# A change to a kernel

A Trainium2 kernel in raw Bass. Each change is traced through the code before it is run; then its result is given, and at the end why.

## The inputs

From the reference program:

~~~python
kernel_name = 'mk_adaln_d2_jaxref_r8_daa2c0'
~~~

The reference program's inputs, by name, type and shape:

~~~text
L0_attn_hidden_states: float32 [8, 512, 256]
L0_attn_w_qkv: float32 [256, 384]
L0_attn_k_pos: float32 [8, 16, 8]
L0_attn_v_pos: float32 [8, 16, 8]
L0_attn_k_cw1: float32 [128, 128]
L0_attn_k_cb1: float32 [128]
L0_attn_k_cw2: float32 [128, 8]
L0_attn_k_cb2: float32 [8]
L0_attn_v_cw1: float32 [128, 128]
L0_attn_v_cb1: float32 [128]
L0_attn_v_cw2: float32 [128, 8]
L0_attn_v_cb2: float32 [8]
L0_attn_mem_ck: float32 [8, 1, 8]
L0_attn_mem_cv: float32 [8, 1, 8]
L0_attn_w_gate: float32 [256, 96]
L0_attn_b_gate: float32 [96]
L0_attn_w_out: float32 [256, 256]
L0_ffn_gate_weight: float32 [32, 128, 256]
L0_ffn_up_weight: float32 [32, 128, 256]
L0_ffn_down_weight: float32 [32, 256, 128]
L0_ffn_topk_idx: int32 [2048, 4]
L0_ffn_topk_weight: float32 [2048, 4]
L0_c: float32 [8, 256]
L0_wmod: float32 [256, 1536]
L1_attn_c_attn_w: float32 [256, 768]
L1_attn_c_attn_b: float32 [768]
L1_attn_c_proj_w: float32 [256, 256]
L1_attn_c_proj_b: float32 [256]
L1_attn_cam_gate: float32 [128]
L1_attn_cam_w0: float32 [1]
L1_attn_cam_w1: float32 [1]
L1_ffn_ln_w: float32 [256]
L1_ffn_ff_ln_w: float32 [256]
L1_ffn_wq: float32 [256, 2048]
L1_ffn_wk: float32 [256, 512]
L1_ffn_wv: float32 [256, 512]
L1_ffn_wo: float32 [2048, 256]
L1_ffn_wg: float32 [256, 16]
L1_ffn_w1: float32 [16, 256, 256]
L1_ffn_w3: float32 [16, 256, 256]
L1_ffn_w2: float32 [16, 256, 256]
L1_c: float32 [8, 256]
L1_wmod: float32 [256, 1536]
~~~

## The kernel

This version passes the check below. Parts that the changes do not touch are left out, as marked.

~~~python
import math
from contextlib import ExitStack
import numpy as np
import concourse.bass as bass
from concourse import mybir
F32 = mybir.dt.float32
BF16 = mybir.dt.bfloat16
U32 = mybir.dt.uint32
I32 = mybir.dt.int32
ALU = mybir.AluOpType
ACT = mybir.ActivationFunctionType
AX = mybir.AxisListType.X
# ... lines 13 to 20 left out
        self.sem, self.n, self.total, self.values = sem, 0, 0, {}
    def tick(self, by=1):
        self.n += by
        return by
    def mark(self, step, by=1):
        self.n += by
        self.values[step] = self.n
        return by
    def at(self, step):
        return self.values[step] if step in self.values else 1
# ... lines 31 to 46 left out
    def wait_ge(self, sem, value):
        return self
    def then_inc(self, sem, by):
        return self
# ... lines 51 to 136 left out
def program(nc, D, out):
    with ExitStack() as top:
        def sem(n):
            return top.enter_context(nc.semaphore(n))
        def sig(n):
            return Signal(sem(n))
        def sbt(ctx, n, shape, dt=F32):
            return ctx.enter_context(nc.sbuf_tensor(n, shape, dt))
# ... lines 145 to 153 left out
        xout = out.rearrange("b (i p) d -> p (b i) d", p=128)
# ... lines 155 to 184 left out
        def dve_normalise(e, act, dve, b, X, dst, mb, rows=(0, 1, 2, 3)):
            if 0 in rows:
                e.wait_ge(act.sem, act.at(("root", b)))
# ... lines 188 to 194 left out
                                       ).then_inc(dve.sem, dve.mark(("norm", b)))
        def act_root(e, act, dve, b, kind="root", var="var"):
# ... lines 197 to 207 left out
            e.wait_ge(act.sem, act.at((name + "root", b)))
# ... lines 209 to 235 left out
        def phase_a(ctx, slots, owner):
# ... lines 237 to 270 left out
            hT = sb("hT", [128, 2, 512])
# ... lines 272 to 297 left out
            acc = sb("acc", [128, 2, 4, 256])
# ... lines 299 to 305 left out
            to = sb("to", [128, 128])
# ... lines 307 to 311 left out
            c_t, c_l, c_p, pool_ = sig("a_tokens"), sig("a_lists"), sig("a_project"), sig("a_pool")
            c_c, c_id, c_ch, c_z, c_m = sig("a_cond"), sig("a_ident"), sig("a_choices"), sig("a_zeros"), sig("a_modr")
            c_w = [sig(f"a_wmod{i}") for i in range(2)]
# ... lines 315 to 317 left out
            hot = acc[:, 1, :, :].rearrange("p i d -> p (i d)").bitcast(BF16).rearrange("p (c e) -> p c e", c=64)
# ... lines 319 to 331 left out
            c_x = [sig(f"a_x{i}") for i in range(3)]
# ... lines 333 to 354 left out
            def chained(n):
                _, b, i, hf, kind, _, _, _ = quads[n]
# ... lines 357 to 372 left out
            def steps(prepare, compressed, probe, shift, moved, score, times, fold, turn, project, close, after):
# ... lines 374 to 376 left out
                def multiply(n, s):
                    times(n)
                    _, b, i, _, kind, _, _, last = quads[n]
                    if last:
                        due.append((s + 1, fold, n))
                    if chained(n) % 4 == 3:
                        due.extend([(s + 2, turn, b, i), (s + 3, project, b, i)])
                        if i == 3:
                            due.append((s + 3, close, b))
                            if b < 4:
                                due.extend((s + 13 + k, after, b, k) for k in range(9))
                due, first, ended, ran, side = [], 0, 0, 0, Side(iter(()))
                for _ in both(prepare(0), compressed(0, 0)):
                    pass
                for s in range(quads[-1][0] + 5):
# ... lines 392 to 402 left out
                            work.insert(-1, (multiply, ended, s))
                            ended += 1
                        first += 1
# ... lines 406 to 412 stand in the diff
                    order = [(k / parts, side.piece) for k in range(parts)]
                    order += [((k + 0.5) / len(work), *w) for k, w in enumerate(work)]
                    beside = [w[0] for w in order if w[1] is multiply]
                    for k, w in enumerate(looks):
# ... lines 417 to 429 left out
            def idle(*a):
                return iter(())
            def sync(e):
                def load_x(b):
                    if b >= 3:
                        e.wait_ge(c_out.sem, c_out.at(("x", b - 3)))
                    e.dma_start(Xa[:, 4 * (b % 3):4 * (b % 3) + 4, :], xin[:, 4 * b:4 * b + 4, :]
# ... lines 437 to 443 stand in the diff
                    yield
                    yield
                    e.wait_ge(c_kv.sem, c_kv.at(("kv", b)))
# ... lines 447 to 509 left out
                def after(b, k):
                    if k == 0:
                        e.wait_ge(dve.sem, dve.at(("norm", b + 2)))
                        e.dma_start(mb2[:, b % 2, 0:2, :].rearrange("p c d -> p (c d)"),
                                    D["modr"][b:b + 1, 0, 768:1280].to_broadcast([128, 512])
                                    ).then_inc(c_b2.sem, c_b2.mark(("rows", b), 16))
                    elif k == 7:
                        e.wait_ge(dve.sem, dve.at(("norm", 8 + b)))
                        e.dma_start(D["brow"][512 * b:512 * b + 512, :].rearrange("(i p) d -> p i d", p=128),
                                    Xa[:, 4 * (b % 3):4 * (b % 3) + 4, :]).then_inc(c_b.sem, c_b.mark(("rows", b), 16))
                    elif k == 8 and b < 4:
                        e.wait_ge(c_b.sem, c_b.at(("rows", b)))
# ... lines 522 to 524 left out
                e.dma_start(wm[:, 0, :, :], D["wmod0"]).then_inc(c_w[0].sem, c_w[0].mark("w", 16))
                load_x(0)
                e.dma_start(ident[:], D["ident"]).then_inc(c_id.sem, c_id.mark("ident", 16))
                for t, n in ((wq, "wq0"), (rot, "rot0")):
                    e.dma_start(t[:], D[n]).then_inc(c_p.sem, c_p.mark("project", 16))
                e.dma_start(wm[:, 1, :, :], D["wmod1"]).then_inc(c_w[1].sem, c_w[1].mark("w", 16))
# ... lines 531 to 539 left out
                for x in range(4):
                    e.dma_start(K6[48:99, x % 2, x // 2, :, :], D["keyrows"][x // 2]
                                ).then_inc(c_in.sem, c_in.mark("all", 16))
                e.wait_ge(dve.sem, dve.at(("md", 1)))
                e.dma_start(D["modr"][:, 1, :], md[:, 1, :, :].rearrange("b r d -> b (r d)")
                            ).then_inc(c_m.sem, c_m.mark(("md", 1), 16))
                load_mod(e, c_mb[1], 1, ("mod", 1), 0, 0, 1)
                load_x(1)
                load_x(2)
                e.wait_ge(pool_.sem, pool_.at("zero"))
                steps(prepare, compressed, idle, idle, moved, idle, idle, idle, idle, idle, close, after)
            def tensor(e):
                def prepare(b):
                    def project(c0, n, free, step):
                        p, old = RM.take(*free)
                        vacate(e, old)
# ... lines 556 to 563 stand in the diff
                    e.wait_ge(dve.sem, dve.at(("hT", b, 0)))
                    e.wait_ge(act.sem, act.at(("hT", b, 1)))
                    if b == 0:
                        e.wait_ge(c_p.sem, c_p.at("project"))
                    project(512, 128, (dve, ("k", b)), ("k", b))
                    project(640, 64, (dve, ("ksw", b)), ("ksw", b))
                    yield
                    yield
                    for x in range(2):
                        project(128 * x, 128, (dve, ("q", b, x)), ("q", b, x))
                        project(256 + 128 * x, 128, (dve, ("qsw", b, x)), ("qsw", b, x))
# ... lines 575 to 578 left out
                    for s in range(7):
                        at = 128 * s if s < 4 else 128 * s - 448
                        for k in range(2):
                            e.matmul(p[:, 64 * s:64 * s + 64], hT[:, k, at:at + 128], wq[:, k, 576:640],
                                     start=(k == 0), stop=(k == 1)).then_inc(pe.sem, pe.mark(("v9", b)))
                    yield
                    if b == 0:
                        e.wait_ge(c_in.sem, c_in.at("all"))
# ... lines 587 to 679 left out
                def probe(b, u, kind, gs):
# ... lines 681 to 701 left out
                                     start=False, stop=True).then_inc(pe.sem, pe.mark(("top", b, u, kind, gs[0])))
                        return
                    rows, n = (96, 128) if kind else (80, 128 * i + 128)
# ... lines 705 to 711 left out
                             ).then_inc(pe.sem, pe.mark(("top", b, u, kind, gs[0])))
# ... lines 713 to 720 left out
                def score(n, q4):
                    _, b, i, hf, kind, kt, first, last = quads[n]
                    hh, y = 4 * hf + q4, b % 2
                    rows = (83, 99)[kind]
# ... lines 725 to 746 left out
                def times(n):
                    _, b, i, hf, kind, kt, first, last = quads[n]
# ... lines 749 to 771 left out
                def turn(b, i):
                    p, old = RP.take(act, ("oT", b, i))
                    vacate(e, old)
                    e.wait_ge(dve.sem, dve.at(("acc", 4 * (4 * b + i) + 3)))
# ... lines 776 to 778 left out
                def project(b, i):
# ... lines 780 to 785 left out
                def modulation(layer):
                    if layer == 0:
                        e.wait_ge(act.sem, act.at("silu"))
                    e.wait_ge(c_w[layer].sem, c_w[layer].at("w"))
# ... lines 790 to 795 left out
                def running():
# ... lines 797 to 799 left out
                    for c in range(4):
                        e.matmul(PS[:, 4 + c, :], below, flat[:, 512 * c:512 * c + 512], start=True, stop=False)
                        four = hot[:, 16 * c:16 * c + 16, :].rearrange("p (g j) e -> p g j e", j=4)
# ... lines 803 to 815 left out
                steps(prepare, compressed, probe, idle, moved, score, times, fold, turn, project, idle, idle)
            def scalar(e):
                def prepare(b):
# ... lines 819 to 826 stand in the diff
                    yield
                    yield
                    for x in range(2):
# ... lines 830 to 833 left out
                    if b == 0:
                        e.wait_ge(pool_.sem, pool_.at("zero"))
# ... lines 836 to 846 left out
                    if b == 0:
                        e.wait_ge(c_in.sem, c_in.at("all"))
# ... lines 849 to 858 left out
                def compressed(b, i):
# ... lines 860 to 873 left out
                    e.wait_ge(pool_.sem, pool_.at(("im2", b, i)))
# ... lines 875 to 909 left out
                def after(b, k):
# ... lines 911 to 918 left out
                e.dma_start(ti.rearrange("p (i k) -> p i k", k=4), D["tidx"].rearrange("(i p) k -> p i k", p=128)
                            ).then_inc(c_ch.sem, c_ch.mark("all", 16))
# ... lines 921 to 929 left out
            def vector(e):
# ... lines 931 to 954 left out
                def prepare(b):
                    y = b % 2
                    mb = mb2[:, y, :, :]
                    e.wait_ge(c_x[b % 3].sem, c_x[b % 3].at(("x", b)))
# ... lines 959 to 968 left out
                    e.wait_ge(c_mb[y].sem, c_mb[y].at(("mod", b)))
                    for k in range(4):
                        dve_normalise(e, act, dve, b, X, h, mb, (k,))
                        if k < 3:
# ... lines 973 to 980 stand in the diff
                    yield
                    yield
                    p = RM.of(("k", b))
                    if b:
                        e.wait_ge(c_kr.sem, c_kr.at(("kr", b - 1)))
                    if b == 0:
                        e.wait_ge(c_p.sem, c_p.at("project"))
# ... lines 988 to 1021 left out
                    if b == 0:
                        places()
                        e.wait_ge(c_in.sem, c_in.at("all"))
# ... lines 1025 to 1067 left out
                    e.tensor_reduce(z4[:, 0, :], cs[:], AX, ALU.max).then_inc(dve.sem, dve.mark(("top", b, i)))
# ... lines 1069 to 1133 left out
                    e.wait_ge(pe.sem, pe.at(("top", b, u, kind, gs[0])))
# ... lines 1135 to 1137 left out
                                    ).then_inc(dve.sem, dve.mark(("top", b, u, kind, gs[0])))
# ... lines 1139 to 1143 left out
                def fold(n):
                    _, b, i, hf, kind, _, _, _ = quads[n]
# ... lines 1146 to 1159 left out
                    e.tensor_tensor(av, av, tv, ALU.add).then_inc(dve.sem, dve.mark(("acc", c)))
                def after(b, k):
# ... lines 1162 to 1179 left out
                            e.wait_ge(c_b2.sem, c_b2.at(("rows", b)))
                        dve_normalise(e, act, dve, 8 + b, lambda g: X(g - 32), Xa[:, 4 * (b % 3):4 * (b % 3) + 4, :],
                                      mb2[:, b % 2, :, :], (k - 3,))
                def project(b, i):
# ... lines 1184 to 1187 left out
                    e.wait_ge(c_ch.sem, c_ch.at("all"))
# ... lines 1189 to 1192 left out
                                    ).then_inc(dve.sem, dve.mark("hot"))
# ... lines 1194 to 1248 left out
                def places():
# ... lines 1250 to 1255 left out
                    e.tensor_tensor(early, early, hot, ALU.mult).then_inc(dve.sem, dve.tick())
# ... lines 1257 to 1292 left out
                steps(prepare, compressed, probe, shift, idle, idle, idle, fold, idle, project, idle, after)
            def pool(e):
                e.memset(v9[:], 1.0).then_inc(pool_.sem, pool_.tick())
                chain(e, pool_)
                e.memset(qsp[64:128, :, 2, :], 0.0).then_inc(pool_.sem, pool_.mark("zero"))
                e.dma_start(tok[:], D["tok"]).then_inc(c_t.sem, c_t.mark("tok", 16))
# ... lines 1299 to 1305 stand in the diff
                    yield
                    e.wait_ge(dve.sem, dve.at(("top", b, i)))
                    e.tensor_tensor(cs[:], cs[:], z4[:, 0, :].unsqueeze(2).to_broadcast([128, 32, 33]), ALU.subtract
                                    ).then_inc(pool_.sem, pool_.tick())
                    yield
                    e.wait_ge(dve.sem, dve.at(("imtop", b, i)))
                    e.tensor_tensor(im2[:], im[:], z4[:, 1, 0:8].unsqueeze(2).to_broadcast([128, 8, 33]), ALU.subtract
                                    ).then_inc(pool_.sem, pool_.mark(("im2", b, i)))
                    for _ in range(8):
                        yield
                def times(n):
                    if n == 0:
                        e.wait_ge(dve.sem, dve.at("slots"))
                    if n % 3 == 0 and n < 192:
                        c = n // 3
                        e.wait_ge(act.sem, act.at(("exp", 3 * c, 3)))
                        e.indirect_dma_start(D["list"], bass.IndirectOffsetOnAxis(slots[:, c:c + 1], 0),
# ... lines 1323 to 1327 left out
        def phase_bc(ctx, slots, owner, first):
            def sb(n, shape, dt=F32):
                return sbt(ctx, "bc_" + n, shape, dt)
            T = 48
            lnw, wk, wv, wq, y0, h0, hT0, W = first
            order = (4, 5, 6, 7, 0, 1, 2, 3)
            Xs = sb("X", [128, 32, 256])
# ... lines 1335 to 1338 left out
            ids = sb("ids", [128, T, 2], U32)
# ... lines 1340 to 1350 left out
            mc = sb("mod", [128, 3, 3, 256])
            h = sb("h", [128, 4, 256])
            hT = sb("hT", [128, 2, 512])
# ... lines 1354 to 1363 left out
            tw = W[:, 12032:12096].rearrange("p (g k) -> p g k", k=4)
            gb = hT0[:, 1, :, :].rearrange("p k (a d) -> p (k a) d", d=256)
            sums = y0[:, 1, :, :]
            pe, dve, act = sig("bc_tensor"), sig("bc_vector"), sig("bc_scalar")
            c_in, c_i, c_w = sig("bc_inputs"), sig("bc_ids"), sig("bc_gates")
            c_out = sig("bc_out")
            c_f, c_fw = sig("bc_first"), sig("bc_firstw")
            c_x = [sig(f"bc_x{i}") for i in range(6)]
# ... lines 1372 to 1378 left out
            def X(g):
                return Xs[:, g, :]
            def steps(front, main, tile, begin):
                for _ in front(0):
                    pass
                ahead, mains, t = iter(()), [], 0
# ... lines 1385 to 1401 stand in the diff
                def mod(n):
                    e.dma_start(mc[:, n % 3, :, :].rearrange("p c d -> p (c d)"),
                                D["modr"][order[n]:order[n] + 1, 1, 0:768].to_broadcast([128, 768])
                                ).then_inc(c_mc[n % 3].sem, c_mc[n % 3].mark(n, 16))
                def rows(b):
                    e.dma_start(Xs[:, 4 * b:4 * b + 4, :], xout[:, 4 * b:4 * b + 4, :]
                                ).then_inc(c_x[b].sem, c_x[b].mark("x", 16))
# ... lines 1409 to 1415 left out
                def main(n):
                    for _ in range(22):
# ... lines 1418 to 1420 left out
                    e.dma_start(xout[:, 4 * b:4 * b + 4, :], Xs[:, 4 * b:4 * b + 4, :]).then_inc(c_out.sem, c_out.tick(16))
                    if n + 3 < 8:
                        mod(n + 3)
                    yield
                def begin(k):
                    if k == -11:
                        e.dma_start(lnw[:], D["lnw"]).then_inc(c_f.sem, c_f.tick(16))
                        e.dma_start(mb2[:, 0, :, :].rearrange("p c d -> p (c d)"),
                                    D["modr"][0:1, 1, 768:1536].to_broadcast([128, 768])
                                    ).then_inc(c_f.sem, c_f.mark("norms", 16))
                    elif k == -1:
                        for w, n in ((wk, "wk1"), (wq, "wq1"), (wv, "wv1")):
                            e.dma_start(w[:], D[n]).then_inc(c_fw.sem, c_fw.tick(16))
# ... lines 1434 to 1448 stand in the diff
                e.dma_start(ba[:], D["ba1"]).then_inc(c_in.sem, c_in.tick(16))
                e.dma_start(bv[:], D["bv1"].to_broadcast([128, 256])).then_inc(c_in.sem, c_in.tick(16))
                e.dma_start(lw[:, 0:1], D["cw0"]).then_inc(c_in.sem, c_in.tick(16))
                e.dma_start(lw[:, 1:2], D["cw1c"]).then_inc(c_in.sem, c_in.tick(16))
# ... lines 1453 to 1467 stand in the diff
                for t in range(T):
                    if t >= 4:
                        e.wait_ge(pe.sem, pe.at(("xT", t - 4)))
                    for a in range(2):
                        e.indirect_dma_start(xg[:, t % 4, a, :], None, D["brow"],
                                             bass.IndirectOffsetOnAxis(ids[:, t, a:a + 1], 0)
# ... lines 1474 to 1476 left out
                for b in range(4):
                    if b >= 2:
                        e.wait_ge(dve.sem, dve.at(("gathered", b - 2)))
                    for i in range(4):
                        for k in range(4):
                            c = 16 * b + 4 * i + k
                            e.indirect_dma_start(yg[:, b % 2, i, k, :], None, D["yrow"],
                                                 bass.IndirectOffsetOnAxis(slots[:, c:c + 1], 0)
                                                 ).then_inc(c_y[b].sem, c_y[b].mark("rows", 16))
            def tensor(e):
                def main(n):
                    y = n % 2
                    if n == 0:
                        e.wait_ge(c_in.sem, c_in.at("all"))
                    pe_columns(e, pe, dve, act, R, "hT", (dve, ("norm", n)), h, n)
                    yield
                    e.wait_ge(dve.sem, dve.at(("hT", n, 0)))
                    e.wait_ge(act.sem, act.at(("hT", n, 1)))
# ... lines 1495 to 1648 left out
                        e.wait_ge(dve.sem, dve.at(("top", n, kind, i)))
# ... lines 1650 to 1688 left out
                            e.wait_ge(c_w.sem, c_w.at("all"))
                        e.wait_ge(c_x[b].sem, c_x[b].at("x"))
                        e.wait_ge(c_y[b].sem, c_y[b].at("rows"))
# ... lines 1692 to 1720 left out
                        e.wait_ge(pe.sem, pe.at(("hT", n - 1, 1)))
# ... lines 1722 to 1730 left out
                        e.wait_ge(c_in.sem, c_in.at("all"))
# ... lines 1732 to 1805 left out
                                        ).then_inc(dve.sem, dve.mark(("top", n, kind, i)))
# ... lines 1807 to 1844 left out
                            e.wait_ge(act.sem, act.at(("hroot", 99)))
# ... lines 1846 to 1876 left out
        def phase_d(ctx, slots, owner, tally, ti, tt, first):
# ... lines 1878 to 1889 left out
            HT = sb("HT", [128, 2, 512])
            tr_ = W[:, 9216:11264].rearrange("p (s w t) -> p s w t", s=2, w=2)
            rr = W[:, 11264:12288].rearrange("p (s t) -> p s t", s=2)
            q = W[:, 12288:16384].rearrange("p (a c f t) -> p a c f t", a=2, c=2, f=2)
            kd = W[:, 16384:20480].rearrange("p (c g t) -> p c g t", c=2, g=4)
# ... lines 1895 to 1900 left out
            lg = sb("lg", [128, 4, 16])
            top = sb("top", [128, 4, 8])
            topi = sb("topi", [128, 4, 8], U32)
            topf = owner[:, 64:80].bitcast(F32).rearrange("p (i k) -> p i k", k=4)
            ge = owner[:, 80:96].bitcast(F32).rearrange("p (i k) -> p i k", k=4)
# ... lines 1906 to 1908 left out
            hot = owner[:, 32:64].bitcast(BF16).rearrange("p (i e) -> p i e", e=16)
# ... lines 1910 to 1919 left out
            pe, dve, act, pool_ = sig("d_tensor"), sig("d_vector"), sig("d_scalar"), sig("d_pool")
            c_r, c_wo = sig("d_rope"), sig("d_wo")
            c_in, c_b, c_n, c_x, c_o = sig("d_inputs"), sig("d_table"), sig("d_new"), sig("d_x"), sig("d_out")
            c_mb = [sig(f"d_mod{i}") for i in range(2)]
            c_q = [sig(f"d_q{i}") for i in range(4)]
            c_k = [sig(f"d_k{i}") for i in range(2)]
# ... lines 1926 to 1940 left out
                c = place[g, js[0]] % 12
                return tf[:, c:c + len(js), :].rearrange("p k (x q) -> p k x q", x=4)[:, :, :, 64 * u:64 * u + 64]
            projects = []
# ... lines 1944 to 1964 stand in the diff
                for m in sorted(ahead):
                    before(*ahead[m], 0)
                for n, key in projects:
                    if n < 0:
                        project(*key)
                for n in range(9 * N):
                    if n >= 13 and n % 4 == 1 and (n - 13) // 4 < 2 * N:
                        collect((n - 13) // 4)
                    if n < 8 * N:
                        for n_, key in projects:
                            if n_ == n:
                                project(*key)
                        scores(n)
                    if n >= 6 and n % 2 == 0 and (n - 6) // 2 < 4 * N:
                        turn((n - 6) // 2, 1)
                    if n >= 5 and n % 2 and (n - 5) // 2 < 4 * N:
                        turn((n - 5) // 2, 0)
                    if n < 8 * N:
                        spread(n)
                    if n >= 10 and n % 4 == 2 and (n - 10) // 4 < 2 * N:
                        times((n - 10) // 4)
                    if n >= 12 and n % 4 == 0 and (n - 12) // 4 < 2 * N:
                        out_proj((n - 12) // 4)
                    for b in (n // N - 1, n // N):
                        if 0 <= b < 8 and n - 64 * (b + 1) in late:
                            after(*late[n - 64 * (b + 1)], b)
                    if n < 7 * N and n % N in ahead:
                        before(*ahead[n % N], n // N + 1)
            def idle(*a):
                return iter(())
            def sync(e):
                def before(piece, k, b):
                    if piece != "x":
                        return
                    if b >= 2:
                        e.wait_ge(c_o.sem, c_o.at(("x", b - 2)))
                        e.wait_ge(dve.sem, dve.at(("lg", b - 2)))
                    if b == 0:
# ... lines 2003 to 2005 left out
                        e.dma_start(tok[:], D["tok"]).then_inc(c_in.sem, c_in.mark("all", 16))
                        e.dma_start(wo[:], D["wo1"]).then_inc(c_wo.sem, c_wo.mark("wo", 16))
                        return
                    e.dma_start(xb[:], xout[:, 4 * b:4 * b + 4, :]).then_inc(c_x.sem, c_x.mark(("x", b), 16))
# ... lines 2010 to 2013 left out
                def after(piece, k, b):
# ... lines 2015 to 2017 left out
                    elif piece == "x2":
                        if b < 7:
                            e.wait_ge(dve.sem, dve.at(("norm", b + 1)))
                        else:
                            e.wait_ge(c_o.sem, c_o.at(("x", b - 1)))
                        e.dma_start(xb[:], xout[:, 4 * b:4 * b + 4, :]).then_inc(c_x.sem, c_x.mark(("x2", b), 16))
# ... lines 2024 to 2030 left out
                    elif piece == "lg":
                        e.wait_ge(dve.sem, dve.at(("xa", b)))
                        e.dma_start(xout[:, 4 * b:4 * b + 4, :], xb[:]).then_inc(c_o.sem, c_o.mark(("x", b), 16))
                def project(kind, a, c):
                    if kind == "v":
                        return
                    e.wait_ge(pool_.sem, pool_.at((kind, a, c)))
                    for g in range(4):
                        for s in range(2):
                            if kind == "q":
                                r, sem_ = 64 * (g % 2) + 32 * s, c_q[a % 2 * 2 + c]
# ... lines 2042 to 2052 stand in the diff
                    for k in range(2):
                        p, old = TX.take(act, (name, b, k))
                        vacate(e, old)
                        for i in range(4):
# ... lines 2057 to 2059 left out
                def before(piece, k, b):
                    if piece == "hT" and b:
                        columns("hT", h, ("h", b), b)
                def after(piece, k, b):
                    if piece == "HT":
                        columns("HT", h, ("h2", b), b)
                    elif piece == "lg":
                        p, old = TX.take(dve, ("lg", b))
                        vacate(e, old)
                        e.wait_ge(act.sem, act.at(("HT", b)))
                        for i in range(4):
                            for k in range(2):
                                e.matmul(p[:, 16 * i:16 * i + 16], HT[:, k, 128 * i:128 * i + 128], wg[:, k, :],
                                         start=(k == 0), stop=(k == 1)).then_inc(pe.sem, pe.mark(("lg", b)))
                    elif piece == "rank":
                        p, old = TX.take(dve, ("rank", b))
                        vacate(e, old)
                        e.wait_ge(dve.sem, dve.at(("hot", b)))
# ... lines 2078 to 2082 left out
                        for i in range(4):
                            e.matmul(p[:, 64:80], onesb[:], hot[:, i, :], start=(i == 0), stop=(i == 3)
                                     ).then_inc(pe.sem, pe.mark(("rank", b)))
                def project(kind, a, c):
                    b = a // 4 if kind == "q" else a
                    if b:
                        e.wait_ge(act.sem, act.at(("hT", b)))
# ... lines 2090 to 2103 left out
                def scores(n):
# ... lines 2105 to 2108 left out
                    if i == 0 and f == 0:
                        sem_ = c_q[a % 2 * 2 + hh]
                        e.wait_ge(sem_.sem, sem_.at(("q", a, hh)))
                        if hp % 2 == 0 and hh == 0:
                            e.wait_ge(c_k[hp // 2].sem, c_k[hp // 2].at(("k", b, hp // 2)))
                    for r in range(2):
                        rows = slice(64 * r, 64 * r + 64)
# ... lines 2116 to 2118 left out
                def turn(g, part):
                    js = pair(g, part)
                    if js:
# ... lines 2122 to 2126 left out
                        if part == 0:
                            e.wait_ge(pool_.sem, pool_.at(("p", 2 * g + 1)))
# ... lines 2129 to 2138 left out
                def times(J):
                    b, hp, i, _, _ = unit(4 * J)
# ... lines 2141 to 2152 left out
                def out_proj(J):
                    b, hp, i, _, _ = unit(4 * J)
                    p, old = TX.take(dve, ("y", J))
                    vacate(e, old)
                    if J == 0:
                        e.wait_ge(c_in.sem, c_in.at("all"))
# ... lines 2159 to 2166 left out
            def scalar(e):
                def before(piece, k, b):
# ... lines 2169 to 2172 left out
                    elif piece == "hroot":
                        act_root(e, act, dve, b, "hroot", "hvar")
                    elif piece == "hT":
                        for k in range(2):
                            e.wait_ge(pe.sem, pe.at(("hT", b, k)))
                            e.activation(hT2[:, b % 2, k, :], TX.of(("hT", b, k)), ACT.Copy
                                         ).then_inc(act.sem, act.mark(("hT", b, k)))
                        act.mark(("hT", b), 0)
                def after(piece, k, b):
                    if piece == "h2root":
                        act_root(e, act, dve, b, "h2root", "h2var")
                    elif piece == "HT":
                        for k in range(2):
                            e.wait_ge(pe.sem, pe.at(("HT", b, k)))
                            e.activation(HT[:, k, :], TX.of(("HT", b, k)), ACT.Copy
                                         ).then_inc(act.sem, act.mark(("HT", b, k)))
                        act.mark(("HT", b), 0)
                    elif piece == "ge":
# ... lines 2191 to 2196 stand in the diff
                            e.activation(vt[:, a % 2, 2 * c + s, :], TX.of((kind, a, c, s)), ACT.Copy
                                         ).then_inc(act.sem, act.mark((kind, a, c, s)))
                        act.mark((kind, a, c), 0)
# ... lines 2200 to 2224 left out
            def vector(e):
# ... lines 2226 to 2238 left out
                def rms_rows(name, b, k, w):
                    y = y2[:, b % 2, :, :]
                    if k == 0:
                        e.wait_ge(act.sem, act.at((name + "root", b)))
# ... lines 2243 to 2247 left out
                def before(piece, k, b):
# ... lines 2249 to 2251 left out
                    if piece == "stats":
                        if k == 0:
                            e.wait_ge(c_x.sem, c_x.at(("x", b)))
# ... lines 2255 to 2260 left out
                    elif piece == "norm":
                        if k == 0:
                            e.wait_ge(c_mb[b % 2].sem, c_mb[b % 2].at(("mod", b)))
# ... lines 2264 to 2269 left out
                    elif piece == "h":
                        if k == 0:
                            if b >= 2:
                                e.wait_ge(pe.sem, pe.at(("HT", b - 2)))
                                e.wait_ge(c_p[b % 2].sem, c_p[b % 2].at(("row", b - 2)))
                        rms_rows("h", b, k, lnw[:, 0, :])
                def after(piece, k, b):
# ... lines 2277 to 2283 left out
                            e.wait_ge(pe.sem, pe.at(("hT", b + 1)))
# ... lines 2285 to 2294 left out
                        e.tensor_tensor(xb[:], xb[:], y, ALU.add).then_inc(dve.sem, dve.mark(("xa", b)))
                    elif piece == "lg":
                        e.wait_ge(pe.sem, pe.at(("lg", b)))
                        e.tensor_copy(lg[:].rearrange("p i e -> p (i e)"), TX.of(("lg", b))[:, 0:64]
                                      ).then_inc(dve.sem, dve.mark(("lg", b)))
# ... lines 2300 to 2307 left out
                                        ).then_inc(dve.sem, dve.mark(("ge", b)))
# ... lines 2309 to 2317 left out
                                        ).then_inc(dve.sem, dve.mark(("hot", b)))
                    elif piece == "rank":
                        p = TX.of(("rank", b))
                        e.wait_ge(pe.sem, pe.at(("rank", b)))
# ... lines 2322 to 2326 left out
                                        ).then_inc(dve.sem, dve.mark(("rank", b)))
                    elif piece == "gates":
                        e.wait_ge(act.sem, act.at(("ge", b)))
# ... lines 2330 to 2390 left out
                def project(kind, a, c):
# ... lines 2392 to 2396 left out
                    if key in previous:
                        e.wait_ge(pool_.sem, pool_.at(previous[key]))
# ... lines 2399 to 2403 left out
                def scores(n):
                    b, hp, i, hh, f = unit(n)
                    nk = 128 * i + 128
                    if n == 0:
                        e.wait_ge(c_in.sem, c_in.at("all"))
# ... lines 2409 to 2430 left out
                def collect(J):
                    b, _, i, _, _ = unit(4 * J)
# ... lines 2433 to 2438 left out
            def pool(e):
                def after(piece, j, b):
                    if piece == "meta":
                        if j == 0:
                            e.wait_ge(dve.sem, dve.at(("pos", b)))
                            e.wait_ge(c_n.sem, c_n.at("new"))
                        for m in (2 * j, 2 * j + 1):
                            e.indirect_dma_start(D["xrow"], bass.IndirectOffsetOnAxis(pos[:, b % 2, m:m + 1], 0),
                                                 h[:, m // 4, :], None
                                                 ).then_inc(c_p[b % 2].sem, c_p[b % 2].mark(("row", b), 16))
                def project(kind, a, c):
# ... lines 2450 to 2452 left out
                    if key in previous:
                        kind_, a_, c_ = previous[key]
                        sem_ = c_q[a_ % 2 * 2 + c_] if kind_ == "q" else c_k[c_]
                        e.wait_ge(sem_.sem, sem_.at(previous[key]))
                    e.wait_ge(dve.sem, dve.at(key))
                    e.tensor_tensor(rr[:, 0, :], tr_[:, 0, 0, :], tr_[:, 1, 1, :], ALU.subtract
                                    ).then_inc(pool_.sem, pool_.tick())
                    e.tensor_tensor(rr[:, 1, :], tr_[:, 0, 1, :], tr_[:, 1, 0, :], ALU.add
                                    ).then_inc(pool_.sem, pool_.mark(key))
                def scores(n):
                    if n:
# ... lines 2464 to 2477 stand in the diff
                                    zr[:, n % 7, :].unsqueeze(2).to_broadcast([128, 2, nk]), ALU.mult
                                    ).then_inc(pool_.sem, pool_.mark(("p", n)))
                steps(idle, after, project, scores, idle, idle, idle, idle, idle)
            return ((tensor, vector, scalar, pool, sync),
                    (pe, dve, act, pool_, c_in, c_r, c_wo, c_b, c_n, c_x, c_o, *c_mb, *c_q, *c_k, *c_p), (S, TX))
        def phase_e(ctx, ti, tt, W):
            def sb(n, shape, dt=F32):
                return sbt(ctx, "e_" + n, shape, dt)
            T = 72
            Xs = sb("X", [128, 32, 256])
            place = sb("place", [128, 1])
            kept = sb("kept", [128, 144])
            to = sb("to", [128, 8, 2], U32)
# ... lines 2491 to 2501 left out
            c_gb, c_x = sig("e_gate"), sig("e_x")
# ... lines 2503 to 2515 left out
            def sync(e):
                def rows(t):
                    if t >= 4:
                        e.wait_ge(pe.sem, pe.at(("xT", t - 4)))
                        e.wait_ge(dve.sem, dve.at(("gates", t - 4)))
                    for a in range(2):
                        k = 2 * t + a
                        row = e.value_load(ti[0:1, 0, k:k + 1], min_val=0, max_val=17 * 4096 - 128)
                        e.dma_start(xg[:, t % 4, a, :], D["xrow"][bass.ds(row, 128), :]
                                    ).then_inc(c_g[t % 4].sem, c_g[t % 4].mark(("rows", t), 16))
                def later(b):
                    e.dma_start(Xs[:, 4 * b:4 * b + 4, :], xout[:, 4 * b:4 * b + 4, :]
                                ).then_inc(c_x.sem, c_x.mark("x", 16))
                    e.dma_start(GB[:, b, :], D["modr"][b:b + 1, 1, 1280:1536].to_broadcast([128, 256])
                                ).then_inc(c_gb.sem, c_gb.mark("all", 16))
                rows(0)
                e.dma_start(place[:], D["place"]).then_inc(c_in.sem, c_in.mark("all", 16))
# ... lines 2533 to 2558 left out
            def tensor(e):
                def turn(t):
                    p, old = RT.take(act, ("xT", t))
                    vacate(e, old)
                    e.wait_ge(c_g[t % 4].sem, c_g[t % 4].at(("rows", t)))
# ... lines 2564 to 2628 left out
            def vector(e):
                def gates(t):
                    if t == 0:
                        e.wait_ge(c_in.sem, c_in.at("all"))
# ... lines 2633 to 2637 left out
                    e.wait_ge(c_g[t % 4].sem, c_g[t % 4].at(("rows", t)))
# ... lines 2639 to 2657 left out
                def gate(t):
# ... lines 2659 to 2689 left out
                e.wait_ge(c_gb.sem, c_gb.at("all"))
# ... lines 2691 to 2709 left out
        W = sbt(top, "W", [128, 24576])
# ... lines 2711 to 2782 left out
def kernel(**inputs):
# ... lines 2784 to 2787 left out
    for name, a in layouts({k: np.asarray(v) for k, v in inputs.items()}).items():
        arrays["in_" + name] = a
        aps[name] = nc.dram_tensor("in_" + name, a.shape, mybir.dt.from_np(a.dtype), kind="ExternalInput").ap()
    aps["kvs"] = nc.dram_tensor("kvs", (128, 512), F32, kind="Internal").ap()
    aps["list"] = nc.dram_tensor("list", (96 * 128, 1), U32, kind="Internal").ap()
    aps["brow"] = nc.dram_tensor("brow", (2048, 256), F32, kind="Internal").ap()
    aps["yrow"] = nc.dram_tensor("yrow", (96 * 128, 256), F32, kind="Internal").ap()
    aps["scr"] = nc.dram_tensor("scr", (3, 128, 3, 512), BF16, kind="Internal").ap()
    aps["xrow"] = nc.dram_tensor("xrow", (17 * 4096, 265), F32, kind="Internal").ap()
    aps["modr"] = nc.dram_tensor("modr", (8, 2, 1536), F32, kind="Internal").ap()
    for i in range(2):
        aps[f"acc{i}"] = nc.dram_tensor(f"acc{i}", (4352, 256), F32, kind="Internal").ap()
# ... lines 2800 to 2803 left out
~~~

## The check

Each version is built for the chip and then run in the instruction-level simulator with its race detector on. The run must end, and the outputs must be finite and agree with the reference within bounds. A version can fail by a data race, a semaphore race, a deadlock, NaN or inf, wrong values, a read of memory that it has not written, or a refusal by the build. The simulator fills memory that was never written with NaN and refuses most reads of bytes that still belong to an earlier tile. The race detector takes semaphore waits and drains, with what follows from them, as order. Queue order serves between TensorE's matmuls and transposes, except in the row-tile case below; on another engine it does not order a compute instruction's write after an earlier compute instruction's read, whatever the distance. It also counts as data races, when nothing orders them, two engines on one PSUM bank and 32-partition quadrant, reads included; two matmuls from different row tiles of one tiling mode into one bank and quadrant; and two Pool instructions in which different Q7 cores both read or both write the same 16 partitions, the cores being counted from each operand's start partition. A wait on an engine's compute instruction covers its earlier compute instructions. Most reads of SBUF or PSUM bytes last written under another tensor's name are refused, padding included.

## Change 1, to the kernel above

~~~diff
--- before.py
+++ after.py
@@ -406,7 +406,7 @@
                     if not work and ended < first:
                         work = [(multiply, ended, s)]
                         ended += 1
-                    want = (2.2 * (u + 1) if u < 15 else 33 + 32 * (u - 14) / 15) if b < 8 else 0
+                    want = (2.2 * (u + 1) if u < 15 else 33 + 30 * (u - 14) / 15) if b < 8 else 0
                     parts = math.ceil(max(want - ran, 0))
                     ran += parts
                     looks = [(probe, b, u, *look) for look in probes(u // 8)] if b < 8 else []
@@ -437,7 +437,7 @@
                                 ).then_inc(c_x[b % 3].sem, c_x[b % 3].mark(("x", b), 16))
                 def prepare(b):
                     y = b % 2
-                    for _ in range(10):
+                    for _ in range(8):
                         yield
                     e.wait_ge(dve.sem, dve.at(("kv", b)))
                     e.dma_start(D["kvs"], kv[:]).then_inc(c_kv.sem, c_kv.mark(("kv", b), 16))
@@ -556,8 +556,10 @@
                         for k in range(2):
                             e.matmul(p[0:n, :], wq[:, k, c0:c0 + n], hT[:, k, :], start=(k == 0), stop=(k == 1)
                                      ).then_inc(pe.sem, pe.mark(step))
-                    for _ in range(6):
-                        yield
+                    yield
+                    yield
+                    yield
+                    yield
                     pe_columns(e, pe, dve, act, RM, "hT", (dve, ("norm", b)), h, b)
                     yield
                     yield
@@ -819,8 +821,10 @@
                     y = b % 2
                     yield
                     act_root(e, act, dve, b)
-                    for _ in range(6):
-                        yield
+                    yield
+                    yield
+                    yield
+                    yield
                     act_columns(e, pe, act, RM, "hT", hT, 0, b)
                     yield
                     yield
@@ -973,8 +977,9 @@
                             yield 1
                     if b == 0:
                         gates(1)
-                    for _ in range(5):
-                        yield
+                    yield
+                    yield
+                    yield
                     dve_columns(e, pe, dve, RM, "hT", hT, 0, b)
                     if b == 0:
                         starts()
@@ -1299,7 +1304,7 @@
                 e.dma_start(D["list"], D["list0"]).then_inc(c_t.sem, c_t.mark("tok", 16))
                 e.wait_ge(c_t.sem, c_t.at("tok"))
                 def prepare(b):
-                    for _ in range(21):
+                    for _ in range(19):
                         yield
                 def compressed(b, i):
                     yield
@@ -1385,17 +1390,17 @@
                 for s in range(94):
                     if s % 10 == 0 and s < 80:
                         mains.append(main(s // 10))
-                    if s % 10 == 4 and s < 70:
+                    if s % 10 == 3 and s < 70:
                         ahead = front(s // 10 + 1)
                     if s >= 66:
                         begin(s - 77)
-                    next(ahead, None)
                     for pieces in (mains[-3:-1], mains[-1:]):
                         if t < T + 2:
                             tile(t)
                             t += 1
                         for m in pieces:
                             next(m, None)
+                    next(ahead, None)
             def idle(*a):
                 return iter(())
             def sync(e):
@@ -1434,15 +1439,27 @@
                 def tile(t):
                     if t + 3 < T:
                         weights(t + 3)
+                    if t == 0:
+                        e.dma_start(Xs[:, 20:32, :], xout[:, 20:32, :]).then_inc(c_x[5].sem, c_x[5].mark("x", 16))
+                        mod(1)
+                        mod(2)
+                    elif 8 <= t < 12:
+                        rows(t - 8)
+                    elif t == 12:
+                        e.dma_start(tw[:], D["tw"].rearrange("(i p) k -> p i k", p=128)).then_inc(c_w.sem, c_w.tick(16))
+                    elif 13 <= t < 17:
+                        a = t - 13
+                        e.dma_start(gb[:, a, :], D["modr"][a:a + 1, 0, 1280:1536].to_broadcast([128, 256])
+                                    ).then_inc(c_w.sem, c_w.mark("all", 16))
                     if t >= 2:
                         e.wait_ge(dve.sem, dve.at(("out", t - 2)))
                         e.dma_start(D["yrow"][256 * t - 512:256 * t - 256, :].rearrange("(p a) d -> p (a d)", a=2),
                                     ob[:, (t - 2) % 3, :, :].rearrange("p a d -> p (a d)")
                                     ).then_inc(c_o[(t - 2) % 3].sem, c_o[(t - 2) % 3].mark(t - 2, 16))
+                e.dma_start(ids[:], D["list"].rearrange("(t p a) c -> p t (a c)", p=128, a=2)
+                            ).then_inc(c_i.sem, c_i.mark("ids", 16))
                 e.dma_start(Xs[:, 16:20, :], xout[:, 16:20, :]).then_inc(c_x[4].sem, c_x[4].mark("x", 16))
                 mod(0)
-                e.dma_start(ids[:], D["list"].rearrange("(t p a) c -> p t (a c)", p=128, a=2)
-                            ).then_inc(c_i.sem, c_i.mark("ids", 16))
                 for t in range(3):
                     weights(t)
                 e.dma_start(wa[:], D["wa1"]).then_inc(c_in.sem, c_in.tick(16))
@@ -1453,15 +1470,6 @@
                 e.dma_start(bp[:], D["bp1"].to_broadcast([128, 256])).then_inc(c_in.sem, c_in.tick(16))
                 e.dma_start(cg[:], D["cg1"]).then_inc(c_in.sem, c_in.tick(16))
                 e.dma_start(wp[:], D["wp1"]).then_inc(c_in.sem, c_in.mark("all", 16))
-                mod(1)
-                mod(2)
-                e.dma_start(Xs[:, 20:32, :], xout[:, 20:32, :]).then_inc(c_x[5].sem, c_x[5].mark("x", 16))
-                for b in range(4):
-                    rows(b)
-                e.dma_start(tw[:], D["tw"].rearrange("(i p) k -> p i k", p=128)).then_inc(c_w.sem, c_w.tick(16))
-                for a in range(4):
-                    e.dma_start(gb[:, a, :], D["modr"][a:a + 1, 0, 1280:1536].to_broadcast([128, 256])
-                                ).then_inc(c_w.sem, c_w.mark("all", 16))
                 steps(idle, main, tile, begin)
             def pool(e):
                 e.wait_ge(c_i.sem, c_i.at("ids"))
@@ -1944,21 +1952,21 @@
             for b in range(-1, 8):
                 n = 64 * b + 1
                 if b >= 0:
-                    projects += [(n, ("v", b, 1)), (n + 12, ("k", b, 1))]
+                    projects += [(n if b else -9, ("v", b, 1)), (n + 12, ("k", b, 1))]
                     projects += [(n + 16 * hp + 4 + 4 * hh, ("q", 4 * b + hp + 1, hh)) for hp in range(3)
                                  for hh in range(2)]
                 if b < 7:
                     projects += [(n + 44, ("k", b + 1, 0)), (n + 52, ("q", 4 * b + 4, 0)), (n + 56, ("q", 4 * b + 4, 1)),
-                                 (n + 60 if b >= 0 else 1, ("v", b + 1, 0))]
+                                 (n + 60 if b >= 0 else -10, ("v", b + 1, 0))]
             projects.sort()
             turned = [key for n, key in projects if key[0] != "v"]
             previous = dict(zip(turned[1:], turned))
-            ahead = {24: ("x", 0), 28: ("stats", 0), 29: ("stats", 1), 30: ("root", 0), 31: ("norm", 0),
-                     32: ("norm", 1), 33: ("norm", 2), 34: ("norm", 3), 35: ("hstats", 0), 36: ("hstats", 1),
-                     38: ("hroot", 0), 39: ("h", 0), 40: ("h", 1), 41: ("hT", 0)}
+            ahead = {22: ("x", 0), 26: ("stats", 0), 27: ("stats", 1), 28: ("root", 0), 29: ("norm", 0),
+                     30: ("norm", 1), 31: ("norm", 2), 32: ("norm", 3), 33: ("hstats", 0), 34: ("hstats", 1),
+                     36: ("hroot", 0), 38: ("h", 0), 39: ("h", 1), 41: ("hT", 0)}
             late = {-22: ("x2", 0), -1: ("square", 0), 3: ("square", 1), 7: ("square", 2), 11: ("square", 3),
-                    12: ("h2root", 0), 14: ("h2", 0), 15: ("h2", 1), 16: ("HT", 0), 17: ("gate", 0),
-                    18: ("xa", 0), 19: ("lg", 0), 21: ("top", 0), 22: ("hot", 0), 23: ("ge", 0), 24: ("rank", 0),
+                    12: ("h2root", 0), 14: ("h2", 0), 15: ("h2", 1), 17: ("gate", 0), 18: ("HT", 0),
+                    19: ("xa", 0), 20: ("lg", 0), 21: ("top", 0), 22: ("hot", 0), 23: ("ge", 0), 24: ("rank", 0),
                     26: ("gates", 0), 27: ("place", 0)}
             late.update((28 + j, ("meta", j)) for j in range(8))
             def steps(before, after, project, scores, spread, turn, times, out_proj, collect):
@@ -2042,11 +2050,19 @@
                                 e.dma_start(q[r:r + 32, a % 2, c, g // 2, :], rr[32 * g:32 * g + 32, s, :]
                                             ).then_inc(sem_.sem, sem_.mark((kind, a, c), 16))
                                 continue
-                            for r in (32 * s, 64 + 32 * s):
+                            for r in (32 * s, 64 + 32 * s) if a or c else (32 * s,):
                                 e.dma_start(kd[r:r + 32, c, g, :], rr[32 * g:32 * g + 32, s, :]
                                             ).then_inc(c_k[c].sem, c_k[c].mark((kind, a, c), 16))
+                def new(n):
+                    k = n - 5
+                    if 0 <= k < 17:
+                        e.dma_start(D["xrow"][4096 * k:4096 * k + 256, :], D["row0"]).then_inc(c_n.sem, c_n.tick(16))
+                    elif 17 <= k < 51:
+                        r = (k - 17) // 2 * 256
+                        e.dma_start(D[f"acc{k % 2}"][r:r + 256, :], D["zero0"].to_broadcast([256, 256])
+                                    ).then_inc(c_n.sem, c_n.mark("new", 16))
                 e.dma_start(rope[:], D["rope1"]).then_inc(c_r.sem, c_r.mark("rope", 16))
-                steps(before, after, project, idle, idle, idle, idle, idle, idle)
+                steps(before, after, project, new, idle, idle, idle, idle, idle)
             def tensor(e):
                 def columns(name, src, ready, b):
                     e.wait_ge(dve.sem, dve.at(ready))
@@ -2191,6 +2207,12 @@
                         e.wait_ge(dve.sem, dve.at(("ge", b)))
                         e.activation(ge[:], ge[:], ACT.Exp).then_inc(act.sem, act.mark(("ge", b)))
                 def project(kind, a, c):
+                    if (kind, a, c) == ("k", 0, 0):
+                        e.wait_ge(pool_.sem, pool_.at((kind, a, c)))
+                        for g in range(4):
+                            for s in range(2):
+                                e.dma_start(kd[64 + 32 * s:96 + 32 * s, c, g, :], rr[32 * g:32 * g + 32, s, :]
+                                            ).then_inc(c_k[c].sem, c_k[c].tick(16))
                     if kind == "v":
                         for s in range(2):
                             e.wait_ge(pe.sem, pe.at((kind, a, c, s)))
@@ -2464,14 +2486,7 @@
                         scale(n - 1)
                     if n == 8 * N - 1:
                         scale(n)
-                def new(k):
-                    if k < 17:
-                        e.dma_start(D["xrow"][4096 * k:4096 * k + 256, :], D["row0"]).then_inc(c_n.sem, c_n.tick(16))
-                    elif k < 51:
-                        r = (k - 17) // 2 * 256
-                        e.dma_start(D[f"acc{k % 2}"][r:r + 256, :], D["zero0"].to_broadcast([256, 256])).then_inc(c_n.sem, c_n.mark("new", 16))
                 def scale(n):
-                    new(n)
                     nk = 128 * (n // 4 % 4) + 128
                     e.wait_ge(dve.sem, dve.at(("inv", n)))
                     e.tensor_tensor(ef[:, n % 7, :, 0:nk], ef[:, n % 7, :, 0:nk],
~~~

### Trace

1. Hunks in order.
 - Phase A `want`: the final slope drops from 32 to 30.
 - Phase A `prepare`: leading yields fall in sync (10 to 8), tensor (6 to 4), scalar (6 to 4), vector (5 to 3) and pool (21 to 19).
 - Phase BC `steps`: `front` starts at `s % 10 == 3`, and `next(ahead)` runs after the tiles and mains.
 - Phase BC sync: `x5`, `mod(1)`, `mod(2)`, `rows`, `tw` and `gb` move into `tile(t)`; `ids` moves up. Semaphores c_x, c_mc, c_w, c_i.
 - Phase D schedule: the first `v` projects move to -10 and -9; `ahead` and `late` are renumbered.
 - Phase D sync: `k,0,0` writes only rows 32s of `kd`; `new` arrives here, on c_n.
 - Phase D scalar: it writes rows 64+32s of `kd` for `k,0,0`, on c_k[0].
 - Phase D pool: `new` is removed.

2. Phase A. Every engine loses exactly two leading pieces, so PE's `pe_columns` (6 to 4), ACT's `act_columns` (1+6 to 1+4) and DVE's `dve_columns` keep their offsets. Sync's `kvs` store and pool's entry to `compressed` shift by two as well. At u=29 `want` goes from 33+32=65 to 33+30=63, matching the two pieces removed.

3. Could the earlier pieces overwrite live data? `hT` is refilled after PE's transposes, and a wait on them covers PE's earlier instructions, the old projections included. PE vacates PSUM through `vacate(e, old)`, and sync waits `dve.at(("kv", b))` before storing. Could PE at piece 4 wait on a `norm` that DVE issues later, with a fold between them? Some DVE yields and the meaning of `yield 1` in `Side` are left out. Folds are queued at `s + 1`, a step after their multiply, which leaves slack. No printed line shows a cycle.

4. BC `steps`. The first advance of front(1) was at the start of s=4; now it is at the end of s=3. Only `mains.append` and `begin` lie between those points. front(7) had advances at 64..70 before main(7)'s first piece, seven of them; now 63..69, also seven. A front still gets ten advances before replacement. Sync, tensor, scalar and vector share this loop, so order changes alike on them.

5. BC sync loads. At t=0: `weights(3)`, then x5, mod(1), mod(2). front(0) and main(0) need c_x[4], mod(0) and c_in "all", all issued before `steps`. front(1) starts at s=3, after sync's tile(0). Could `weights(3)` wait on something that needs x5? Its body is left out; a wait on tile 0 would need ids, gathers and tile work, all before front(1) in engine order. No cycle.

6. `rows(0..3)` come at t=8..11 (s=4,5), `tw` at 12 and `gb` at 13..16 (s=8). Before t=16's branch sync has waited on out(13). The gather of b=0 belongs to n=4, whose front starts at s=33; all tiles end at s=24. c_w counts 16 for `tw` plus 4×16, so "all"=80, with increments from one queue and a wait for the full sum. mod(3) comes only in main(0) after its yields, so c_mc marks keep their order. `ids` still precedes pool's wait on c_i.

7. Phase D `new` on sync: `scores` slot n runs 0..511, k=n-5. k=0..16 writes xrow blocks. k=17 gives acc1 rows 0..255 and k=18 acc0 rows 0..255; k=49 and 50 give r=4096, ending at 4352, the tensor's size. There are 51 DMAs, so c_n reaches 816. Pool's only shown use waits `c_n.at("new")` at `meta` j=0, slot 64+28=92, while sync issues the last at 55. Could sync need pool past 92 first? Its projects up to 55 wait on pool's same slots, and `x2` at 42 waits on norm(1), issued at 29..32. This closes. The copies are plain DRAM to DRAM, which the Trainium skill allows from SP.

8. The split `kd` load. Sync issues g=4 by s=2, eight DMAs (128), for rows 32s; scalar issues eight with `tick(16)` for rows 64+32s and 96 at the top. Together these are the former sixteen, the same bytes and partitions. Is the marked value right? The phase returns `(tensor, vector, scalar, pool, sync)`; built in that order scalar ticks to 128 first and sync's last mark is 256. `at` returning 1 when unset serves a forward reference. The driver is left out; the printed tuple order supports 256.

9. Can a wait for 256 be met early? The Trainium skill's DMA page warns that two DMAs in flight on one semaphore can fill each other's count; here 256 is the full sum of all sixteen, so it means all landed. k(1,0) is issued at slot 45 after later projects. Pool's next `rr` write, for q(0,0), waits `sem_.at(previous[key])`=256, protecting both queues' reads of `rr`. Scalar waits `pool_.at((kind, a, c))` first. ACT is an HWDGE queue, with no cast.

10. The `v` move. The list is now k00 at -19, q00 -11, v00 -10, v01 -9, q01 -7. `turned` drops `v`, so `previous` is unchanged. PE, ACT and DVE follow one order; ACT passes k00 after pool, which needs DVE and PE k00. `vt[:, 0, ...]` is read later by `times`. No cycle.

11. `ahead`: x at 22, after `lg`(b-2) at 20, whose sync store on c_o and DVE mark it waits for. root 28 precedes norm 29; hroot 36 precedes h 38. `h` at 38 waits on HT(b-2) and row(b-2); meta ends at 35. `late`: h2 at 14 and 15, HT 18, xa 19, lg 20. PE's lg waits on act HT(b). Slot 20 also holds `out_proj`, so TX is taken for y and then lg; rank with y at slot 24 has the same pattern, and both are vacated through waits. All engines again share the order.

12. The riskiest new access is scalar's half of `kd` with its shared c_k[0]; it is closed by the full count of 256 at PE's `("k", b, hp // 2)` wait and pool's `previous` wait. The residual doubts are left-out lines: the order in which engines are traced, and DVE yields in phase A. No shown line leads to a failure, so the forecast is that the version passes.

Verdict before the run: it passes the check (chance of passing: 82 in 100).

### Result

The version passed the check. It also gave the right result on a Trainium2 chip.

## Why change 1 passed

A near version failed with a semaphore race:

~~~text
SemaphoreRace: Pool (I-53075) waits for semaphore $200 d_k0 >= 128, which can be met by SP (I-54855) (incremented it to 16), Activation (I-49279) (incremented it to 32), SP (I-54856) (incremented it to 48), Activation (I-49280) (incremented it to 64), SP (I-54857) (incremented it to 80), Activation (I-49281) (incremented it to 96), SP (I-54858) (incremented it to 112), Activation (I-49282) (incremented it to 128) and also by Activation (I-49281) (incremented it to 96), SP (I-54858) (incremented it to 112), Activation (I-49282) (incremented it to 128), SP (I-54859) (incremented it to 144), Activation (I-49283) (incremented it to 160), SP (I-54860) (incremented it to 176), Activation (I-49284) [cut]
~~~

From that version to this one:

~~~diff
--- before.py
+++ after.py
@@ -2213,5 +2213,5 @@
                             for s in range(2):
                                 e.dma_start(kd[64 + 32 * s:96 + 32 * s, c, g, :], rr[32 * g:32 * g + 32, s, :]
-                                            ).then_inc(c_k[c].sem, c_k[c].mark((kind, a, c), 16))
+                                            ).then_inc(c_k[c].sem, c_k[c].tick(16))
                     if kind == "v":
                         for s in range(2):
~~~

The place most at risk is the split load of `kd` for key `("k", 0, 0)`. Sync now writes rows `32 * s` with `c_k[c].mark((kind, a, c), 16)`, and scalar writes rows `64 + 32 * s` on the same semaphore with `c_k[c].tick(16)`. Each side issues 4 × 2 = 8 DMAs, 128 per side and 256 together.

`mark` stores the running count under the key; `tick` only counts. With `tick` on scalar, the only value stored for the key is sync's last, 256. Pool's `e.wait_ge(sem_.sem, sem_.at(previous[key]))`, before it rewrites `rr`, then needs all sixteen DMAs.

The near version had `mark` on scalar. Its message shows Pool waiting for `d_k0 >= 128`, which different mixtures of SP and Activation increments can meet. The ids run Activation, Pool, SP, as in the tuple `(tensor, vector, scalar, pool, sync)`: scalar's count of 128 was stored when Pool's wait was built. How 256 reaches Pool before sync is traced lies in left-out lines, likely an earlier pass.

The rule comes from the message and the DMA page: a partial count on a semaphore shared by DMAs in flight does not say which have landed. Before the change all sixteen were marked by sync alone. The chip run also gave the right result.

The trace in hindsight. Steps 8, 9 and 12 decided it: sixteen DMAs, a full count of 256, and Pool and PE waiting on that key. Step 8 is right that "the printed tuple order supports 256" as sync's last mark, since scalar counts its 128 before sync; the order alone does not show that Pool reads that value. In that tuple pool stands before sync, so in one pass in that order Pool would find no 256, only the fallback 1. The near version's Pool got 128, scalar's value. The trace quoted `tick(16)` but never said that `mark` there would lower Pool's wait. Step 8 rested on the left-out driver, step 3 on left-out DVE yields, and step 5 on the left-out body of `weights`; the pass settles these doubts for the checker, and the chip run gave right values. One slip changes nothing: step 6 puts the `gb` loads of t=13..16 at s=8, but at two tiles a step they run at s=6 to 8.

To carry over. When one key's DMAs are split over two engines on one semaphore, check which engine's increment stores the value that waits look up, in the order the engines are traced; it must be the full sum of both.
